# First trips of the projection loops and of the main loop's output part written out ahead of the register loops, on the four compute engines

A Trainium2 kernel in raw Bass, reviewed for correctness before it was run.

## The reference

~~~python
import numpy as np
import jax
import jax.numpy as jnp
def _softmax(x, axis=-1):
    return jax.nn.softmax(x, axis=axis)
def _gelu(x):
    return jax.nn.gelu(x, approximate=True)
def _silu(x):
    return jax.nn.silu(x)
def _sigmoid(x):
    return jax.nn.sigmoid(x)
def _layernorm(x, axis=-1, eps=1e-05):
    m = jnp.mean(x, axis=axis, keepdims=True)
    v = jnp.var(x, axis=axis, keepdims=True)
    return (x - m) / jnp.sqrt(v + eps)
def _scatter_add(tgt, idx, src, axis=0):
    return tgt.at[idx].add(src)
def _segment_sum(src, seg, n):
    return jax.ops.segment_sum(src, seg, n)
kernel_name = 'mk_prb_d1_jaxref_r4_8a2246'
def setup_inputs(seed: int=0):
    np.random.seed(seed)
    _w = jnp.asarray
    def _L0_attn_setup():
        import jax, jax.numpy as jnp
        import numpy as np
        import math
        EMBED_DIM = 256
        NUM_HEADS = 16
        HEAD_DIM = EMBED_DIM // NUM_HEADS
        MAX_POS = 128
        SPARSE_TOPK = 32
        B, T = (8, 128)
        key = jax.random.key(seed)
        ks = jax.random.split(key, 12)
        s = 1.0 / math.sqrt(EMBED_DIM)
        inp = {'x': jax.random.normal(ks[0], (B, T, EMBED_DIM), dtype=jnp.float32), 'Wq': jax.random.uniform(ks[1], (EMBED_DIM, EMBED_DIM), jnp.float32, -s, s), 'bq': jax.random.uniform(ks[2], (EMBED_DIM,), jnp.float32, -s, s), 'Wk': jax.random.uniform(ks[3], (EMBED_DIM, EMBED_DIM), jnp.float32, -s, s), 'bk': jax.random.uniform(ks[4], (EMBED_DIM,), jnp.float32, -s, s), 'Wv': jax.random.uniform(ks[5], (EMBED_DIM, EMBED_DIM), jnp.float32, -s, s), 'bv': jax.random.uniform(ks[6], (EMBED_DIM,), jnp.float32, -s, s), 'Wo': jax.random.uniform(ks[7], (EMBED_DIM, EMBED_DIM), jnp.float32, -s, s), 'bo': jax.random.uniform(ks[8], (EMBED_DIM,), jnp.float32, -s, s), 'head_gates': jnp.ones((NUM_HEADS,), dtype=jnp.float32), 'rel_bias': 0.02 * jax.random.normal(ks[9], (2 * MAX_POS - 1, NUM_HEADS), dtype=jnp.float32)}
        return inp
    _L0_attn_in = _L0_attn_setup()
    def _L0_ffn_setup():
        import jax, jax.numpy as jnp
        import numpy as np
        import math
        D_IN = 256
        FEATURES = (1024, 1024, 256)
        BATCH, SEQ = (8, 512)
        def _conn_dense(kernel_bool, x):
            w = jnp.where(kernel_bool, jnp.float32(1.0), jnp.float32(-1.0))
            return x @ w
        key = jax.random.key(seed)
        kx, kk0, kk1, kk2 = jax.random.split(key, 4)
        x = jax.random.normal(kx, (BATCH, SEQ, D_IN), dtype=jnp.float32)
        k0 = jax.random.randint(kk0, (2 * D_IN, FEATURES[0]), 0, 2).astype(jnp.bool_)
        k1 = jax.random.randint(kk1, (FEATURES[0], FEATURES[1]), 0, 2).astype(jnp.bool_)
        k2 = jax.random.randint(kk2, (FEATURES[1], FEATURES[2]), 0, 2).astype(jnp.bool_)
        s0 = jnp.asarray(1.0 / math.sqrt(2 * D_IN), dtype=jnp.float32)
        s1 = jnp.asarray(1.0 / math.sqrt(FEATURES[0]), dtype=jnp.float32)
        s2 = jnp.asarray(1.0 / math.sqrt(FEATURES[1]), dtype=jnp.float32)
        return {'x': x, 'k0': k0, 'k1': k1, 'k2': k2, 's0': s0, 's1': s1, 's2': s2}
    _L0_ffn_in = _L0_ffn_setup()
    _d = {'L0_attn_x': _L0_attn_in['x'], 'L0_attn_Wq': _L0_attn_in['Wq'], 'L0_attn_bq': _L0_attn_in['bq'], 'L0_attn_Wk': _L0_attn_in['Wk'], 'L0_attn_bk': _L0_attn_in['bk'], 'L0_attn_Wv': _L0_attn_in['Wv'], 'L0_attn_bv': _L0_attn_in['bv'], 'L0_attn_Wo': _L0_attn_in['Wo'], 'L0_attn_bo': _L0_attn_in['bo'], 'L0_attn_head_gates': _L0_attn_in['head_gates'], 'L0_attn_rel_bias': _L0_attn_in['rel_bias'], 'L0_ffn_k0': _L0_ffn_in['k0'], 'L0_ffn_k1': _L0_ffn_in['k1'], 'L0_ffn_k2': _L0_ffn_in['k2'], 'L0_ffn_s0': _L0_ffn_in['s0'], 'L0_ffn_s1': _L0_ffn_in['s1'], 'L0_ffn_s2': _L0_ffn_in['s2']}
    _x0 = _d['L0_attn_x']
    _d['L0_attn_x'] = jax.random.normal(jax.random.fold_in(jax.random.key(seed), 1), (8, 1024, 256), dtype=_x0.dtype)
    del _x0
    return _d
def reference(L0_attn_x, L0_attn_Wq, L0_attn_bq, L0_attn_Wk, L0_attn_bk, L0_attn_Wv, L0_attn_bv, L0_attn_Wo, L0_attn_bo, L0_attn_head_gates, L0_attn_rel_bias, L0_ffn_k0, L0_ffn_k1, L0_ffn_k2, L0_ffn_s0, L0_ffn_s1, L0_ffn_s2):
    def _L0_attn_ref(x, Wq, bq, Wk, bk, Wv, bv, Wo, bo, head_gates, rel_bias):
        import jax, jax.numpy as jnp
        import numpy as np
        import math
        EMBED_DIM = 256
        NUM_HEADS = 16
        HEAD_DIM = EMBED_DIM // NUM_HEADS
        MAX_POS = 128
        SPARSE_TOPK = 32
        B, T = (8, 128)
        Bb, Tt, C = x.shape
        H, D = (NUM_HEADS, HEAD_DIM)
        q = (x @ Wq.T + bq).reshape(Bb, Tt, H, D).transpose(0, 2, 1, 3)
        k = (x @ Wk.T + bk).reshape(Bb, Tt, H, D).transpose(0, 2, 1, 3)
        v = (x @ Wv.T + bv).reshape(Bb, Tt, H, D).transpose(0, 2, 1, 3)
        scores = jnp.einsum('bhqd,bhkd->bhqk', q, k) / math.sqrt(D)
        idx = jnp.arange(Tt)
        rel = idx[None, :] - idx[:, None] + (MAX_POS - 1)
        pos_bias = rel_bias[rel].transpose(2, 0, 1)[None]
        scores = scores + pos_bias
        if SPARSE_TOPK > 0:
            topk_vals, _ = jax.lax.top_k(scores, SPARSE_TOPK)
            thresh = topk_vals[..., -1:]
            scores = jnp.where(scores >= thresh, scores, -jnp.inf)
        weights = jax.nn.softmax(scores, axis=-1)
        gated = weights * head_gates[None, :, None, None]
        attn_out = jnp.einsum('bhqk,bhkd->bhqd', gated, v)
        attn_out = attn_out.transpose(0, 2, 1, 3).reshape(Bb, Tt, C)
        return attn_out @ Wo.T + bo
    def _L0_ffn_ref(x, k0, k1, k2, s0, s1, s2):
        import jax, jax.numpy as jnp
        import numpy as np
        import math
        D_IN = 256
        FEATURES = (1024, 1024, 256)
        BATCH, SEQ = (8, 512)
        def _conn_dense(kernel_bool, x):
            w = jnp.where(kernel_bool, jnp.float32(1.0), jnp.float32(-1.0))
            return x @ w
        h = jnp.concatenate([x, -x], axis=-1)
        h = s0 * _conn_dense(k0, h)
        h = jax.nn.relu(h) * 2
        h = s1 * _conn_dense(k1, h)
        h = jax.nn.relu(h) * 2
        h = s2 * _conn_dense(k2, h)
        return h
    x = L0_attn_x
    xn = _layernorm(x, axis=-1)
    x = x + _L0_attn_ref(xn, L0_attn_Wq, L0_attn_bq, L0_attn_Wk, L0_attn_bk, L0_attn_Wv, L0_attn_bv, L0_attn_Wo, L0_attn_bo, L0_attn_head_gates, L0_attn_rel_bias) + _L0_ffn_ref(xn, L0_ffn_k0, L0_ffn_k1, L0_ffn_k2, L0_ffn_s0, L0_ffn_s1, L0_ffn_s2)
    return x
_drawn_inputs = setup_inputs
def setup_inputs(seed=0):
    import zlib
    import numpy as np
    out = dict(_drawn_inputs(seed))
    spreads = {'L0_attn_head_gates': (1.0, 0.6)}
    factors = {'L0_attn_bq': 26.107,
     'L0_attn_bk': 200.0,
     'L0_attn_bv': 6.925,
     'L0_attn_bo': 3.562,
     'L0_attn_rel_bias': 99.78,
     'L0_attn_Wq': 3.508}
    for name, (base, spread) in spreads.items():
        noise = np.random.default_rng([zlib.crc32(name.encode()), seed]).standard_normal(out[name].shape)
        drawn = base * np.exp(spread * noise) if base else spread * noise
        out[name] = jnp.asarray(drawn.astype(out[name].dtype))
    for name, factor in factors.items():
        out[name] = (out[name] * factor).astype(out[name].dtype)
    return out
~~~

## The kernel before

This version passed the check below.

Parts that the change does not touch are left out, as marked.

~~~python
from contextlib import ExitStack
import concourse.bass as bass
from concourse import mybir
ALU = mybir.AluOpType
ACT = mybir.ActivationFunctionType
AX = mybir.AxisListType
F32 = mybir.dt.float32
BF16 = mybir.dt.bfloat16
I32 = mybir.dt.int32
U8 = mybir.dt.uint8
P = 128
B, T, C = 8, 1024, 256
H, D = 16, 16
MAX_POS = 128
NREL = 2 * MAX_POS - 1
TOPK = 32
HID = 1024
KT = C // P
HT = HID // P
QT = T // P
TILES = B * T // P
PER = 4
GROUPS = B * H * QT // PER
BODIES = B * H // 2
LAG_O = H
NCH = 16
CH = T // NCH
CAND = NCH * 8
VC = D + 1
LOW = -3.0e38
EPS = 1e-5
HALF_ULP = 2.0 ** -24 * (1 + 2.0 ** -20)
TINY = 1e-38
BAND = 5 * P
GLEN = 768
PAIRS = ((0, 0), (1, 0), (2, 0), (0, 1), (1, 1), (0, 2))
ROWS = D * len(PAIRS)
R_LEFT, R_RIGHT = ROWS + 3, ROWS + 9
FB_STEPS = 8
N_FF, N_FFO = 9, 11
def build(nc, x, wq, wk, wv, wo, bq, bk, bv, bo, gates, relb, k0, k1, k2, s0, s1, s2, out):
    x_t = x.rearrange("b (n p) c -> (b n) p c", p=P)
    out_t = out.rearrange("b (n p) c -> (b n) p c", p=P)
    q_d = nc.dram_tensor("q_parts", (B * H, 3, D, T), BF16).ap()
    k_d = nc.dram_tensor("k_parts", (B * H, 3, D, T), BF16).ap()
    v_d = nc.dram_tensor("v_rows", (B * H, P, QT, VC), F32).ap()
    xt_d = nc.dram_tensor("xn_cols", (TILES, P, KT * P), F32).ap()
    g_d = nc.dram_tensor("bias_line", (H, 3, GLEN), BF16).ap()
    c_d = nc.dram_tensor("bias_const", (H, 9, T), BF16).ap()
    y_d = nc.dram_tensor("ffn_rows", (TILES, P, C), F32).ap()
    with ExitStack() as ctx:
        def sb(name, shape, dt):
            return ctx.enter_context(nc.sbuf_tensor(name, shape, dt))
        def sem(name):
            return ctx.enter_context(nc.semaphore(name))
        ps_s = ctx.enter_context(nc.psum_tensor("ps_s", [P, 2, T], F32))
        ps_t = ctx.enter_context(nc.psum_tensor("ps_t", [P, T], F32))
        ps_o = ctx.enter_context(nc.psum_tensor("ps_o", [P, 512], F32))
        ps_f = ctx.enter_context(nc.psum_tensor("ps_f", [P, 512], F32))
# ... lines 60 to 174 left out
        top_step = sem("top_step")
        ln_step = sem("ln_step")
        thresh_set = sem("thresh_set")
        sign_set = sem("sign_set")
# ... lines 179 to 199 left out
        o_set = sem("o_set")
        o_out = sem("o_out")
        def ff_base(i, with_o):
            return i * N_FFO + (N_FF - N_FFO) * LAG_O if with_o else i * N_FF
        FF_TAIL = ff_base(BODIES, True) - 2 * (BODIES - LAG_O)
        def group(i, p, lag):
            return (i, p - lag) if p >= lag else (i - 1, p - lag + 4)
        def steps(i, p, first, tail):
            if tail:
                return False, p < 1, p < 2, p < 3
            return True, not first or p >= 1, not first or p >= 2, not first or p >= 3
        def whole(eng, body, tail):
            body(0, True, False)
            with eng.Fori(1, LAG_O) as i:
                body(i, False, False)
            with eng.Fori(LAG_O, BODIES) as i:
                body(i, False, True)
            tail()
        def store_chunk(sp, i, u):
            n = 2 * i + u
            sp.wait_ge(xnt_set, n + 1)
            sp.dma_start(xt_d[bass.ds(8 * i + 4 * u, 4)].rearrange("j p c -> p j c"),
                         xnt[u].rearrange("p j k q -> p j (k q)")).then_inc(xnt_out, 16)
            for z, dram in ((0, q_d), (1, k_d)):
                sp.wait_ge(part3_set, 2 * n + z + 1)
                for m in range(2):
                    for r in range(3):
                        sp.dma_start(dram[bass.ds(16 * i + 8 * m, 8), r, :, 512 * u:512 * (u + 1)],
                                     parts[z][:, r, m, :]).then_inc(parts_out[z], 16)
            sp.wait_ge(vout_set, n + 1)
            sp.dma_start(v_d[bass.ds(16 * i, H), :, 4 * u:4 * u + 4, :].rearrange("h p j c -> p h (j c)"),
                         v_out.rearrange("p h j c -> p h (j c)")).then_inc(vout_out, 16)
        block = ctx.enter_context(nc.Block())
        @block.sync
        def _(sp):
            for dst, src in ((line[:, 129:129 + NREL], relb), (line[:, 129 + NREL:129 + 2 * NREL], relb),
                             (qk_b[:, 0:2], bq), (qk_b[:, 2:4], bk),
                             (bv_r[:, :], bass.AP(bv.tensor, bv.offset, [[0, P], [1, C]])),
                             (bo_r[:, :], bass.AP(bo.tensor, bo.offset, [[0, P], [1, C]])),
                             (gate_r[:, :], bass.AP(gates.tensor, gates.offset, [[0, P], [1, H]])),
                             (s_r[:, 0:1], bass.AP(s0.tensor, s0.offset, [[0, P], [1, 1]])),
                             (s_r[:, 1:2], bass.AP(s1.tensor, s1.offset, [[0, P], [1, 1]])),
                             (s_r[:, 2:3], bass.AP(s2.tensor, s2.offset, [[0, P], [1, 1]]))):
                sp.dma_start(dst, src).then_inc(small_in, 16)
            for dst, src in ((w_q, wq), (w_k, wk), (w_v, wv), (w_o[:, :, :], wo)):
                sp.dma_start(dst, src.rearrange("(k p) n -> p k n", p=P)).then_inc(proj_in, 16)
            def load_chunk(i, u):
                sp.dma_start(xa[u], x_t[bass.ds(8 * i + 4 * u, 4)].rearrange("j p c -> p j c")
                             ).then_inc(xa_in[u], 16)
            load_chunk(0, 0)
            load_chunk(0, 1)
            with sp.Fori(0, B - 1) as i:
                for u in range(2):
                    sp.wait_ge(xa_free, 2 * i + u + 1)
                    load_chunk(i + 1, u)
                    store_chunk(sp, i, u)
            for u in range(2):
                store_chunk(sp, B - 1, u)
            for dst, src in ((k0_u, k0), (k1_u, k1), (k2_u, k2)):
                sp.dma_start(dst, src.rearrange("(k p) n -> p k n", p=P)).then_inc(bits_in, 16)
            sp.wait_ge(line_step, 9)
            sp.dma_start(g_d, line_p).then_inc(line_out, 16)
            for z in range(4):
                sp.dma_start(c_d[:, :, 256 * z:256 * (z + 1)], const9).then_inc(line_out, 16)
            sp.wait_ge(line_out, 80)
            sp.wait_ge(xnt_out, 16 * 2 * B)
            for z in range(2):
                sp.wait_ge(parts_out[z], 96 * 2 * B)
            sp.wait_ge(vout_out, 16 * 2 * B)
            sp.sem_inc(a_done, 1)
            sp.wait_ge(a_done, 5)
            def load_qk(i, b):
# ... lines 272 to 276 left out
                for dst, src in ((q_hat[b][0:48, :], qs[0]), (q_hat[b][48:80, :], qs[0, 0:2]),
# ... lines 278 to 280 left out
                                 (k_hat[b][ROWS:R_RIGHT, :], c_d[bass.ds(i % H, 1)][0])):
                    sp.dma_start(dst, src).then_inc(qk_in[b], 16)
            def load_v(i, b):
                bh = (i // H) * 2 * H + (i % H) + b * H
                sp.dma_start(v_hat[b][:, 0:QT * VC], v_d[bass.ds(bh, 1)][0].rearrange("p a c -> p (a c)")
                             ).then_inc(v_in[b], 16)
            def body(i, first, with_o, first_o=False):
                if not first:
                    sp.wait_ge(score_ps, 16 * i - 8)
# ... lines 290 to 292 left out
                gs = g_d[bass.ds(i % H, 1)]
                sp.dma_start(bias[:, :, :], bass.AP(gs.tensor, gs.offset, [[1, P], [GLEN, 3], [1, BAND]])
                             ).then_inc(bias_in, 16)
                load_qk(i, 1)
# ... lines 297 to 304 left out
                if with_o:
                    if not first_o:
                        sp.wait_ge(o_set, i - LAG_O)
                        sp.dma_start(out_t[bass.ds(i - LAG_O - 1, 1)][0], o_row[:, :]).then_inc(o_out, 16)
                    sp.wait_ge(y_out, 16 * i)
                    sp.dma_start(y_in[:, :], y_d[bass.ds(i - LAG_O, 1)][0]).then_inc(y_in_s, 16)
                if not first:
                    sp.wait_ge(pv_ps, 4 * i - 2)
# ... lines 313 to 315 left out
                load_v(i, 1)
            body(0, True, False)
            with sp.Fori(1, LAG_O) as i:
                body(i, False, False)
            body(LAG_O, False, True, True)
            with sp.Fori(LAG_O + 1, BODIES) as i:
                body(i, False, True)
            sp.wait_ge(y_set, BODIES)
            sp.dma_start(y_d[BODIES - 1], y_row[:, :]).then_inc(y_out, 16)
            sp.wait_ge(o_set, BODIES - LAG_O)
            sp.dma_start(out_t[BODIES - LAG_O - 1], o_row[:, :]).then_inc(o_out, 16)
            sp.wait_ge(y_out, 16 * BODIES)
            with sp.Fori(BODIES - LAG_O, BODIES) as n:
                sp.wait_ge(o_set, n)
                sp.dma_start(y_in[:, :], y_d[bass.ds(n, 1)][0]).then_inc(y_in_s, 16)
                sp.wait_ge(o_set, n + 1)
                sp.dma_start(out_t[bass.ds(n, 1)][0], o_row[:, :]).then_inc(o_out, 16)
            sp.wait_ge(o_out, 16 * TILES)
        @block.tensor
        def _(pe):
            pe.wait_ge(consts_set, 1)
            pe.wait_ge(proj_in, 64)
            with pe.Fori(0, B) as i:
                for u in range(2):
                    n = 2 * i + u
                    pe.wait_ge(xn_set, n + 1)
                    pe.wait_ge(xnt_set, n)
                    for j in range(4):
                        for kt in range(KT):
                            mm = pe.transpose(ps_s[:, 0, (2 * j + kt) * P:(2 * j + kt + 1) * P],
                                              xn[:, j, kt * P:(kt + 1) * P], ident[:, :])
                    mm.then_inc(xnt_ps, 1)
                    pe.wait_ge(xnt_set, n + 1)
                    for z, w, ps in ((0, w_q, ps_s[:, 1, :]), (1, w_k, ps_t[:, :])):
                        pe.wait_ge(full_set, 2 * n)
                        for m in range(2):
                            for kt in range(KT):
                                mm = pe.matmul(ps[:, 512 * m:512 * (m + 1)], w[:, kt, m * P:(m + 1) * P],
                                               xnt[u][:, :, kt, :], start=(kt == 0), stop=(kt == KT - 1))
                        mm.then_inc(proj_ps, 1)
                    pe.wait_ge(vtmp_set, 2 * n)
                    for j in range(4):
                        dst = (ps_o if j < 2 else ps_f)[:, (j % 2) * C:(j % 2 + 1) * C]
                        for kt in range(KT):
                            mm = pe.matmul(dst, xnt[u][:, j, kt, :], w_v[:, kt, :],
                                           start=(kt == 0), stop=(kt == KT - 1))
                        if j % 2:
                            mm.then_inc(vproj_ps, 1)
            pe.wait_ge(vtmp_set, 4 * B)
            pe.wait_ge(full_set, 4 * B)
            pe.sem_inc(a_done, 1)
            pe.wait_ge(a_done, 5)
            def score_tile(i, p, j, first):
                b, iq, slot = p // 2, (p % 2) * PER + j, j % 2
                if not first or p or j >= 2:
                    pe.wait_ge(score_set, 16 * i + 4 * p + j - 1)
                for half in range(2):
                    lo, hi = 4 * half, 4 * half + 4
                    regions = ((R_LEFT, lo, min(hi, iq - 3)),
                               (ROWS, max(lo, iq - 3), min(hi, iq + 2)),
                               (R_RIGHT, max(lo, iq + 2), hi))
                    regions = [r for r in regions if r[1] < r[2]]
                    band = [r for r in regions if r[0] == ROWS]
                    for n, (rows, a, z) in enumerate(regions):
                        mm = pe.matmul(ps_s[:, slot, a * P:z * P], q_hat[b][0:rows, iq * P:(iq + 1) * P],
                                       k_hat[b][0:rows, a * P:z * P], start=(n == 0),
                                       stop=(not band and n == len(regions) - 1), skip_group_check=True)
                    for _, a, z in band:
                        off = (a - iq + 3) * P
                        for r in range(3):
                            mm = pe.matmul(ps_s[:, slot, a * P:z * P], exch[:, :],
                                           bias[:, r, off:off + (z - a) * P], start=False,
                                           stop=(r == 2), skip_group_check=True)
                mm.then_inc(score_ps, 1)
            def pv(i, p):
                b = p // 2
# ... lines 392 to 394 left out
                for kb in range(QT):
                    s = kb % 4
                    mm = pe.matmul(ps_o[32 * s:32 * s + 32, :], v_hat[b][:, kb * VC:kb * VC + 32],
                                   probs_t[:, kb, :], start=(kb < 4), stop=(kb >= 4),
                                   skip_group_check=True)
                mm.then_inc(pv_ps, 1)
            def pv_rows(i, p):
                pe.wait_ge(pv_set, 4 * i + p + 1)
                for j in range(PER):
                    mm = pe.transpose(ps_o[:, j * P:(j + 1) * P], o_cols[:, j * P:(j + 1) * P], ident[:, :])
                mm.then_inc(pvt_ps, 1)
            def flag_sum(i, p):
                pe.wait_ge(flag_set, 4 * i + p + 1)
                pe.wait_ge(trans_set, 16 * i + 4 * p)
                pe.matmul(ps_t[0:1, 0:5], ones[:, :], flags[:, :], start=True, stop=True).then_inc(flag_ps, 1)
            def trans_tile(i, p, j):
                t = 16 * i + 4 * p + j
# ... lines 412 to 416 left out
                for kb in range(QT):
                    mm = pe.transpose(ps_t[:, kb * P:(kb + 1) * P], probs[:, j, kb * P:(kb + 1) * P],
                                      ident[:, :])
                mm.then_inc(trans_ps, 1)
            def ff_stage(base, k, half=None):
                if half != 1:
# ... lines 423 to 450 left out
                if half != 0:
                    mm.then_inc(ff_ps, 1)
            def period(i, p, first=False, tail=False, with_o=False):
                do_s, _, do_m, do_v = steps(i, p, first, tail)
                base = ff_base(i, with_o)
# ... lines 456 to 470 left out
                if do_s:
# ... lines 472 to 475 left out
                    elif with_o:
                        pe.wait_ge(arow_set, i - LAG_O + 1)
                        ff_stage(base, 9)
                if do_m:
# ... lines 480 to 492 left out
                if do_m:
                    trans_tile(*group(i, p, 2), 2)
                    trans_tile(*group(i, p, 2), 3)
            def body(i, first, with_o):
                for p in range(4):
                    period(i, p, first=first, with_o=with_o)
            def tail():
                for p in range(3):
                    period(BODIES, p, tail=True)
                with pe.Fori(BODIES - LAG_O, BODIES) as n:
                    pe.wait_ge(arow_set, n + 1)
                    base = 2 * n + FF_TAIL - 9
                    ff_stage(base, 9)
                    ff_stage(base, 10)
            pe.wait_ge(w_set, 1)
            whole(pe, body, tail)
        @block.scalar
        def _(act):
            act.wait_ge(consts_set, 1)
            act.wait_ge(small_in, 160)
            act.mul(bq4[:, :], qk_b[:, 0:2], 0.25)
            with act.Fori(0, B) as i:
                for u in range(2):
                    n = 2 * i + u
                    act.wait_ge(mv_set, n + 1)
                    act.wait_ge(rstd_set, n)
                    act.activation(std[:, :], mv[:, :, 1], ACT.Sqrt, bias=eps_t[:, :]).then_inc(std_set, 1)
                    act.wait_ge(xnt_ps, n + 1)
                    act.wait_ge(xnt_out, 16 * n)
                    act.copy(xnt[u].rearrange("p j k q -> p (j k q)"), ps_s[:, 0, :]).then_inc(xnt_set, 1)
                    for z, ps in ((0, ps_s[:, 1, :]), (1, ps_t[:, :])):
                        act.wait_ge(proj_ps, 2 * n + z + 1)
                        act.wait_ge(rest_set, 2 * n)
                        for m in range(2):
                            ins = act.activation(full[z][:, 512 * m:512 * (m + 1)],
                                                 ps[:, 512 * m:512 * (m + 1)], ACT.Identity,
                                                 bias=(bq4 if z == 0 else qk_b)[:, 2 * z + m:2 * z + m + 1],
                                                 scale=0.25 if z == 0 else 1.0)
                        ins.then_inc(full_set, 1)
                        act.wait_ge(full_set, 2 * n + z + 1)
                        act.wait_ge(parts_out[z], 96 * n)
                        act.copy(parts[z][:, 0].rearrange("p m t -> p (m t)"), full[z]
                                 ).then_inc(part1_set, 1)
                        act.wait_ge(rest_set, 2 * n + z + 1)
                        act.copy(parts[z][:, 1].rearrange("p m t -> p (m t)"), rest).then_inc(part2_set, 1)
            act.wait_ge(part2_set, 4 * B)
            act.sem_inc(a_done, 1)
            act.wait_ge(a_done, 5)
            def sign(i, p, j):
                slot = 4 * (p % 2) + j
                if j % 2 == 0:
                    act.wait_ge(thresh_set, 8 * i + 2 * p + j // 2 + 1)
                act.activation(signs[:, slot, :], scores[:, slot, :], ACT.Sign,
                               bias=neg_t[:, slot:slot + 1], accum_out=counts[:, slot:slot + 1]
                               ).then_inc(sign_set, 1)
            def flag_rows(i, p):
                act.wait_ge(sign_set, 16 * i + 4 * p + 4)
                act.activation(flags[:, 0:4], counts[:, 4 * (p % 2):4 * (p % 2) + 4], ACT.Relu, scale=2.0,
                               bias=flag_b[:, :], accum_out=flags[:, 4:5]).then_inc(flag_set, 1)
            def flag_ints(i, p, g0):
                act.wait_ge(flag_ps, 4 * i + p + 1)
                if not g0:
                    act.wait_ge(signs_final, 4 * i + p)
                act.copy(flags_i[:, :], ps_t[0:1, 0:5]).then_inc(flag_read, 1)
            def exp(i, p, j, g0):
                slot = 4 * (p % 2) + j
                if not g0:
                    act.wait_ge(trans_ps, 16 * i + 4 * p + j - 3)
                act.activation(probs[:, j, :], scores[:, slot, :], ACT.Exp, bias=neg_m[:, slot:slot + 1]
                               ).then_inc(exp_set, 1)
            def copy_scores(i, p, j, early):
                act.wait_ge(score_ps, 16 * i + 4 * p + j + 1)
                if j == 0 and not early:
                    act.wait_ge(signs_final, 4 * i + p - 1)
                    act.wait_ge(exp_set, 16 * i + 4 * p - 4)
                act.copy(scores[:, 4 * (p % 2) + j, :], ps_s[:, j % 2, :]).then_inc(score_set, 1)
            def copy_trans(i, p, j, g0):
                act.wait_ge(trans_ps, 16 * i + 4 * p + j + 1)
                if j == 0 and not g0:
                    act.wait_ge(pv_ps, 4 * i + p)
                act.activation(probs_t[:, :, j * P:(j + 1) * P],
                               ps_t[:, :].rearrange("p (k q) -> p k q", k=QT), ACT.Relu
                               ).then_inc(trans_set, 1)
            def copy_pv(i, p, g0):
                act.wait_ge(pv_ps, 4 * i + p + 1)
                if not g0:
                    act.wait_ge(pvt_ps, 4 * i + p)
                act.copy(o_cols[:, :], ps_o[:, :]).then_inc(pv_set, 1)
            def ff_copy(base, k, i=None):
                act.wait_ge(ff_ps, base + k + 1)
# ... lines 583 to 592 left out
                else:
                    act.wait_ge(o_set, i)
                    ins = act.copy(p_out[:, :], ps_f[:, 0:C])
                ins.then_inc(ff_set, 1)
            def period(i, p, first=False, tail=False, with_o=False):
                do_s, do_t, do_m, do_v = steps(i, p, first, tail)
                base = ff_base(i, with_o)
# ... lines 600 to 634 left out
                if do_s:
                    if p < 3:
                        ff_copy(base, (2, 4, 7)[p])
                    elif with_o:
                        ff_copy(base, 10, i - LAG_O)
                if do_m:
                    copy_trans(*gm, 3, g0m)
            def body(i, first, with_o):
                for p in range(4):
                    period(i, p, first=first, with_o=with_o)
            def tail():
                for p in range(3):
                    period(BODIES, p, tail=True)
                with act.Fori(BODIES - LAG_O, BODIES) as n:
                    base = 2 * n + FF_TAIL - 9
                    ff_copy(base, 9)
                    ff_copy(base, 10, n)
            whole(act, body, tail)
        @block.vector
        def _(dve):
            dve.wait_ge(small_in, 160)
            dve.wait_ge(consts_set, 1)
            dve.tensor_scalar(line[:, 0:129], zeros[:, 0:129], line[:, 129:130], None, ALU.add)
            dve.tensor_scalar(line[:, 639:GLEN], zeros[:, 0:GLEN - 639], line[:, 638:639], None, ALU.add
                              ).then_inc(line_step, 1)
            dve.wait_ge(line_step, 1)
            dve.tensor_copy(line_p[:, 0], line).then_inc(line_step, 1)
            dve.wait_ge(line_step, 2)
            dve.tensor_tensor(line_r, line, line_p[:, 0], ALU.subtract).then_inc(line_step, 1)
            dve.wait_ge(line_step, 3)
            dve.tensor_copy(line_p[:, 1], line_r).then_inc(line_step, 1)
            dve.wait_ge(line_step, 4)
            dve.tensor_tensor(line_p[:, 2], line_r, line_p[:, 1], ALU.subtract).then_inc(line_step, 1)
            dve.wait_ge(line_step, 5)
            for r in range(3):
                dve.tensor_scalar(const9[:, r], zeros, line_p[:, r, 0:1], None, ALU.add)
                dve.tensor_scalar(const9[:, 3 + r], zeros, line_p[:, r, 0:1], None, ALU.subtract)
                ins = dve.tensor_scalar(const9[:, 6 + r], zeros, line_p[:, r, GLEN - 1:GLEN], None, ALU.add)
            ins.then_inc(line_step, 4)
            with dve.Fori(0, B) as i:
                for u in range(2):
                    n = 2 * i + u
                    dve.sem_clear(ln_step)
                    dve.wait_ge(xa_in[u], 16 * i + 16)
                    for j in range(4):
                        ins = dve.bn_stats(stats[:, j, :], xa[u][:, j, :])
                    ins.then_inc(ln_step, 1)
                    dve.wait_ge(ln_step, 1)
                    for j in range(4):
                        ins = dve.bn_aggr(mv[:, j, :], stats[:, j, :])
                    ins.then_inc(mv_set, 1)
                    dve.wait_ge(std_set, n + 1)
                    dve.reciprocal(rstd[:, :], std[:, :]).then_inc(rstd_set, 1)
                    dve.wait_ge(rstd_set, n + 1)
                    dve.wait_ge(xnt_ps, n)
                    for j in range(4):
                        ins = dve.tensor_scalar(xn[:, j, :], xa[u][:, j, :], mv[:, j, 0:1],
                                                rstd[:, j:j + 1], ALU.subtract, ALU.mult)
                    ins.then_inc(xn_set, 1)
                    dve.wait_ge(xn_set, n + 1)
                    dve.sem_inc(xa_free, 1)
                    for z in range(2):
                        dve.wait_ge(part1_set, 2 * n + z + 1)
                        dve.wait_ge(part3_set, 2 * n + z)
                        dve.tensor_tensor(rest, full[z], parts[z][:, 0].rearrange("p m t -> p (m t)"),
                                          ALU.subtract).then_inc(rest_set, 1)
                        dve.wait_ge(vproj_ps, 2 * n + z + 1)
                        dve.wait_ge(vout_set, n)
                        dve.tensor_tensor(v_tmp[:, 2 * z:2 * z + 2, :],
                                          (ps_f if z else ps_o)[:, :].rearrange("p (j c) -> p j c", j=2),
                                          bv_r[:, :].rearrange("p (o c) -> p o c", o=1).to_broadcast([P, 2, C]),
                                          ALU.add).then_inc(vtmp_set, 1)
                        dve.wait_ge(part2_set, 2 * n + z + 1)
                        dve.tensor_tensor(parts[z][:, 2].rearrange("p m t -> p (m t)"), rest,
                                          parts[z][:, 1].rearrange("p m t -> p (m t)"), ALU.subtract
                                          ).then_inc(part3_set, 1)
            dve.wait_ge(bits_in, 48)
            dve.tensor_tensor(w_0[:, :, :], k0_u[:, 0:2], k0_u[:, 2:4], ALU.subtract).then_inc(w0_diff, 1)
            dve.wait_ge(w0_diff, 1)
            dve.wait_ge(part3_set, 4 * B)
            dve.sem_inc(a_done, 1)
            dve.wait_ge(a_done, 5)
            def thresholds(i, p, x2):
                slots = [4 * (p % 2) + 2 * x2 + y for y in range(2)]
                dve.wait_ge(score_set, 16 * i + 4 * p + 2 * x2 + 2)
                dve.wait_ge(thresh_set, 8 * i + 2 * p + x2)
                dve.sem_inc(went_on, 1)
                dve.sem_clear(top_step)
                for y, slot in enumerate(slots):
                    row = scores[:, slot, :].rearrange("p (a c e) -> p c a e", c=NCH, e=2)
                    for c in range(NCH):
                        ins = dve.max(cand[:, y, 8 * c:8 * c + 8], row[:, c])
                    ins.then_inc(top_step, 1)
                done = 2
                for r in range(TOPK // 8):
# ... lines 730 to 740 left out
                dve.wait_ge(top_step, done)
                dve.tensor_scalar(neg_m[:, s:s + 2], best[:, :, 0], -1.0, None, ALU.mult)
                last = best[:, :, TOPK - 1]
                dve.tensor_scalar(abs_t[:, :], last, HALF_ULP, TINY, ALU.mult, ALU.max).then_inc(top_step, 1)
                dve.wait_ge(top_step, done + 1)
                dve.scalar_tensor_tensor(out=abs_t2[:, :], in0=last, scalar=-HALF_ULP, in1=abs_t[:, :],
                                         op0=ALU.mult, op1=ALU.max).then_inc(top_step, 1)
                dve.wait_ge(top_step, done + 2)
                dve.tensor_tensor(neg_t[:, s:s + 2], abs_t2[:, :], last, ALU.subtract).then_inc(thresh_set, 1)
            def full_search(i, p, j):
                slot = 4 * (p % 2) + j
# ... lines 752 to 782 left out
            def normalise(i, p, g0):
# ... lines 784 to 786 left out
                dve.tensor_reduce(o_sum[:, :, :],
                                  ps_o[:, :].rearrange("p (j s c) -> p j s c", j=PER, s=4)[:, :, :, 0:VC]
                                  .rearrange("p j s c -> p j c s"), AX.X, ALU.add).then_inc(osum_set, 1)
                dve.wait_ge(osum_set, 4 * i + p + 1)
                dve.reciprocal(o_rz[:, :], o_sum[:, :, D]).then_inc(orz_set, 1)
            def period(i, p, first=False, tail=False, with_o=False):
                _, do_t, do_m, do_v = steps(i, p, first, tail)
                if do_t:
# ... lines 795 to 799 left out
                if do_t:
                    thresholds(*group(i, p, 1), 1)
            def body(i, first, with_o):
                for p in range(4):
                    period(i, p, first=first, with_o=with_o)
            def tail():
                for p in range(3):
                    period(BODIES, p, tail=True)
            whole(dve, body, tail)
        @block.gpsimd
        def _(pool):
            pool.memset(ident[:, :], 0.0)
            pool.memset(exch[:, :], 0.0)
            pool.memset(ones[:, :], 1.0)
            pool.memset(eps_t[:, :], EPS)
            pool.memset(flag_b[:, :], 2.0 * (T - 2 * TOPK) - 3.0)
            pool.memset(flat_at[:, 5200:5200 + 256], 0.0)
            pool.memset(v_out[:, :, :, D:VC], 1.0)
            for b in range(2):
                pool.memset(q_hat[b][:, :], 1.0)
                pool.memset(v_hat[b][:, QT * VC:], 0.0).then_inc(pool_step, 1)
            pool.wait_ge(pool_step, 2)
            pool.affine_select(out=ident[:, :], in_=ident[:, :], compare_op=ALU.not_equal, fill=1.0,
                               base=0, pattern=[[-1, P]], channel_multiplier=1)
            pool.affine_select(out=exch[:, :], in_=exch[:, :], compare_op=ALU.not_equal, fill=1.0,
                               base=1 - P, pattern=[[1, P]], channel_multiplier=1).then_inc(pool_step, 1)
            pool.wait_ge(pool_step, 3)
            pool.sem_inc(consts_set, 1)
            pool.wait_ge(small_in, 160)
            for c, (s, f) in enumerate(((0, 4.0), (1, 4.0), (1, -2.0), (2, 2.0), (2, -1.0))):
                ins = pool.tensor_scalar(s_m[:, c:c + 1], s_r[:, s:s + 1], f, None, ALU.mult)
            ins.then_inc(pool_step, 1)
            with pool.Fori(0, B) as i:
                for u in range(2):
                    n = 2 * i + u
                    pool.wait_ge(vtmp_set, 2 * n + 2)
                    pool.wait_ge(vout_out, 16 * n)
                    for j in range(4):
                        ins = pool.tensor_tensor(
                            v_out[:, :, j, 0:D], v_tmp[:, j, :].rearrange("p (h d) -> p h d", h=H),
                            gate_r[:, :].rearrange("p (h o) -> p h o", o=1).to_broadcast([P, H, D]), ALU.mult)
                    ins.then_inc(vout_set, 1)
            pool.wait_ge(vout_set, 2 * B)
            pool.wait_ge(bits_in, 48)
            pool.wait_ge(pool_step, 4)
            pool.tensor_scalar(w_1[:, :, :], k1_u, s_m[:, 1:2], s_m[:, 2:3], ALU.mult, ALU.add)
            pool.tensor_scalar(w_2[:, :, :], k2_u, s_m[:, 3:4], s_m[:, 4:5], ALU.mult, ALU.add
                               ).then_inc(pool_step, 1)
            pool.wait_ge(w0_diff, 1)
            pool.tensor_scalar(w_0[:, :, :], w_0[:, :, :], s_m[:, 0:1], None, ALU.mult).then_inc(pool_step, 1)
            pool.wait_ge(pool_step, 6)
            pool.sem_inc(w_set, 1)
            pool.sem_inc(a_done, 1)
            pool.wait_ge(a_done, 5)
            def mask(i, p, j):
                slot = 4 * (p % 2) + j
                if j == 0:
                    pool.wait_ge(signs_final, 4 * i + p + 1)
                pool.wait_ge(exp_set, 16 * i + 4 * p + j + 1)
                pool.tensor_tensor(probs[:, j, :], probs[:, j, :], signs[:, slot, :], ALU.mult
                                   ).then_inc(masked, 1)
            def attn_rows(i, p):
                pool.wait_ge(orz_set, 4 * i + p + 1)
                tile = ((i // H) % 2) * H + 4 * p
                pool.tensor_tensor(attn[:, bass.ds(tile, PER), bass.ds((i % H) * D, D)], o_sum[:, :, 0:D],
                                   o_rz[:, :].rearrange("p (j o) -> p j o", o=1).to_broadcast([P, PER, D]),
                                   ALU.mult).then_inc(attn_set, 1)
            def take_row(n, groups):
                pool.wait_ge(attn_set, groups)
                pool.tensor_copy(a_row[:, :], attn[:, bass.ds(n % (2 * H), 1), :].rearrange("p o c -> p (o c)")
                                 ).then_inc(arow_set, 1)
            def out_row(n, evacuated):
                pool.wait_ge(ff_set, evacuated)
                pool.wait_ge(y_in_s, 16 * n + 16)
                pool.wait_ge(o_out, 16 * n)
                pool.tensor_tensor(o_row[:, :], p_out[:, :], y_in[:, :], ALU.add).then_inc(o_set, 1)
            def period(i, p, first=False, tail=False, with_o=False):
                do_s, _, do_m, do_v = steps(i, p, first, tail)
                base = ff_base(i, with_o)
                if do_v:
                    attn_rows(*group(i, p, 3))
                if do_s and p == 0:
                    pool.wait_ge(x_in, 32 * i + 32)
                    pool.wait_ge(y_set, i)
                    pool.tensor_tensor(xb[:, :], x_row[:, :], bo_r[:, :], ALU.add).then_inc(xb_set, 1)
                if do_m:
                    for j in range(PER):
# ... lines 887 to 889 left out
                if do_s and p == 3:
                    pool.wait_ge(ff_set, base + N_FF)
                    pool.wait_ge(xb_set, i + 1)
                    pool.wait_ge(y_out, 16 * i)
                    pool.tensor_tensor(y_row[:, :], f_out[:, :], xb[:, :], ALU.add).then_inc(y_set, 1)
                    if with_o:
                        out_row(i - LAG_O, base + N_FFO)
            def body(i, first, with_o):
                for p in range(4):
                    period(i, p, first=first, with_o=with_o)
# ... lines 900 to 906 left out
def kernel(L0_attn_x, L0_attn_Wq, L0_attn_bq, L0_attn_Wk, L0_attn_bk, L0_attn_Wv, L0_attn_bv, L0_attn_Wo,
# ... lines 908 to 926 left out
    aps = {n: nc.dram_tensor(f"in_{n}", a.shape, mybir.dt.from_np(a.dtype), kind="ExternalInput").ap()
           for n, a in arrays.items()}
    out = nc.dram_tensor("out", (B, T, C), F32, kind="ExternalOutput").ap()
# ... lines 930 to 933 left out
~~~

## The change

The change splits the first trip off two kinds of register loop. A helper `chunks` emits the two chunks of trip 0 as straight-line code and then loops over trips 1 to B-1, for TensorE, ScalarE, VectorE and GpSimd. `whole` emits body LAG_O, the first one that produces output rows, before looping over the rest, as the sync engine already does. The work, its order and all semaphore counts are meant to stay as they were.

~~~diff
--- before.py
+++ after.py
@@ -211,9 +211,10 @@
         def whole(eng, body, tail):
             body(0, True, False)
             with eng.Fori(1, LAG_O) as i:
                 body(i, False, False)
-            with eng.Fori(LAG_O, BODIES) as i:
+            body(LAG_O, False, True)
+            with eng.Fori(LAG_O + 1, BODIES) as i:
                 body(i, False, True)
             tail()
         def store_chunk(sp, i, u):
             n = 2 * i + u
@@ -228,8 +229,14 @@
                                      parts[z][:, r, m, :]).then_inc(parts_out[z], 16)
             sp.wait_ge(vout_set, n + 1)
             sp.dma_start(v_d[bass.ds(16 * i, H), :, 4 * u:4 * u + 4, :].rearrange("h p j c -> p h (j c)"),
                          v_out.rearrange("p h j c -> p h (j c)")).then_inc(vout_out, 16)
+        def chunks(eng, chunk):
+            for u in range(2):
+                chunk(0, u)
+            with eng.Fori(1, B) as i:
+                for u in range(2):
+                    chunk(i, u)
         block = ctx.enter_context(nc.Block())
         @block.sync
         def _(sp):
             for dst, src in ((line[:, 129:129 + NREL], relb), (line[:, 129 + NREL:129 + 2 * NREL], relb),
@@ -334,34 +341,34 @@
         @block.tensor
         def _(pe):
             pe.wait_ge(consts_set, 1)
             pe.wait_ge(proj_in, 64)
-            with pe.Fori(0, B) as i:
-                for u in range(2):
-                    n = 2 * i + u
-                    pe.wait_ge(xn_set, n + 1)
-                    pe.wait_ge(xnt_set, n)
-                    for j in range(4):
+            def chunk(i, u):
+                n = 2 * i + u
+                pe.wait_ge(xn_set, n + 1)
+                pe.wait_ge(xnt_set, n)
+                for j in range(4):
+                    for kt in range(KT):
+                        mm = pe.transpose(ps_s[:, 0, (2 * j + kt) * P:(2 * j + kt + 1) * P],
+                                          xn[:, j, kt * P:(kt + 1) * P], ident[:, :])
+                mm.then_inc(xnt_ps, 1)
+                pe.wait_ge(xnt_set, n + 1)
+                for z, w, ps in ((0, w_q, ps_s[:, 1, :]), (1, w_k, ps_t[:, :])):
+                    pe.wait_ge(full_set, 2 * n)
+                    for m in range(2):
                         for kt in range(KT):
-                            mm = pe.transpose(ps_s[:, 0, (2 * j + kt) * P:(2 * j + kt + 1) * P],
-                                              xn[:, j, kt * P:(kt + 1) * P], ident[:, :])
-                    mm.then_inc(xnt_ps, 1)
-                    pe.wait_ge(xnt_set, n + 1)
-                    for z, w, ps in ((0, w_q, ps_s[:, 1, :]), (1, w_k, ps_t[:, :])):
-                        pe.wait_ge(full_set, 2 * n)
-                        for m in range(2):
-                            for kt in range(KT):
-                                mm = pe.matmul(ps[:, 512 * m:512 * (m + 1)], w[:, kt, m * P:(m + 1) * P],
-                                               xnt[u][:, :, kt, :], start=(kt == 0), stop=(kt == KT - 1))
-                        mm.then_inc(proj_ps, 1)
-                    pe.wait_ge(vtmp_set, 2 * n)
-                    for j in range(4):
-                        dst = (ps_o if j < 2 else ps_f)[:, (j % 2) * C:(j % 2 + 1) * C]
-                        for kt in range(KT):
-                            mm = pe.matmul(dst, xnt[u][:, j, kt, :], w_v[:, kt, :],
-                                           start=(kt == 0), stop=(kt == KT - 1))
-                        if j % 2:
-                            mm.then_inc(vproj_ps, 1)
+                            mm = pe.matmul(ps[:, 512 * m:512 * (m + 1)], w[:, kt, m * P:(m + 1) * P],
+                                           xnt[u][:, :, kt, :], start=(kt == 0), stop=(kt == KT - 1))
+                    mm.then_inc(proj_ps, 1)
+                pe.wait_ge(vtmp_set, 2 * n)
+                for j in range(4):
+                    dst = (ps_o if j < 2 else ps_f)[:, (j % 2) * C:(j % 2 + 1) * C]
+                    for kt in range(KT):
+                        mm = pe.matmul(dst, xnt[u][:, j, kt, :], w_v[:, kt, :],
+                                       start=(kt == 0), stop=(kt == KT - 1))
+                    if j % 2:
+                        mm.then_inc(vproj_ps, 1)
+            chunks(pe, chunk)
             pe.wait_ge(vtmp_set, 4 * B)
             pe.wait_ge(full_set, 4 * B)
             pe.sem_inc(a_done, 1)
             pe.wait_ge(a_done, 5)
@@ -510,32 +517,32 @@
         def _(act):
             act.wait_ge(consts_set, 1)
             act.wait_ge(small_in, 160)
             act.mul(bq4[:, :], qk_b[:, 0:2], 0.25)
-            with act.Fori(0, B) as i:
-                for u in range(2):
-                    n = 2 * i + u
-                    act.wait_ge(mv_set, n + 1)
-                    act.wait_ge(rstd_set, n)
-                    act.activation(std[:, :], mv[:, :, 1], ACT.Sqrt, bias=eps_t[:, :]).then_inc(std_set, 1)
-                    act.wait_ge(xnt_ps, n + 1)
-                    act.wait_ge(xnt_out, 16 * n)
-                    act.copy(xnt[u].rearrange("p j k q -> p (j k q)"), ps_s[:, 0, :]).then_inc(xnt_set, 1)
-                    for z, ps in ((0, ps_s[:, 1, :]), (1, ps_t[:, :])):
-                        act.wait_ge(proj_ps, 2 * n + z + 1)
-                        act.wait_ge(rest_set, 2 * n)
-                        for m in range(2):
-                            ins = act.activation(full[z][:, 512 * m:512 * (m + 1)],
-                                                 ps[:, 512 * m:512 * (m + 1)], ACT.Identity,
-                                                 bias=(bq4 if z == 0 else qk_b)[:, 2 * z + m:2 * z + m + 1],
-                                                 scale=0.25 if z == 0 else 1.0)
-                        ins.then_inc(full_set, 1)
-                        act.wait_ge(full_set, 2 * n + z + 1)
-                        act.wait_ge(parts_out[z], 96 * n)
-                        act.copy(parts[z][:, 0].rearrange("p m t -> p (m t)"), full[z]
-                                 ).then_inc(part1_set, 1)
-                        act.wait_ge(rest_set, 2 * n + z + 1)
-                        act.copy(parts[z][:, 1].rearrange("p m t -> p (m t)"), rest).then_inc(part2_set, 1)
+            def chunk(i, u):
+                n = 2 * i + u
+                act.wait_ge(mv_set, n + 1)
+                act.wait_ge(rstd_set, n)
+                act.activation(std[:, :], mv[:, :, 1], ACT.Sqrt, bias=eps_t[:, :]).then_inc(std_set, 1)
+                act.wait_ge(xnt_ps, n + 1)
+                act.wait_ge(xnt_out, 16 * n)
+                act.copy(xnt[u].rearrange("p j k q -> p (j k q)"), ps_s[:, 0, :]).then_inc(xnt_set, 1)
+                for z, ps in ((0, ps_s[:, 1, :]), (1, ps_t[:, :])):
+                    act.wait_ge(proj_ps, 2 * n + z + 1)
+                    act.wait_ge(rest_set, 2 * n)
+                    for m in range(2):
+                        ins = act.activation(full[z][:, 512 * m:512 * (m + 1)],
+                                             ps[:, 512 * m:512 * (m + 1)], ACT.Identity,
+                                             bias=(bq4 if z == 0 else qk_b)[:, 2 * z + m:2 * z + m + 1],
+                                             scale=0.25 if z == 0 else 1.0)
+                    ins.then_inc(full_set, 1)
+                    act.wait_ge(full_set, 2 * n + z + 1)
+                    act.wait_ge(parts_out[z], 96 * n)
+                    act.copy(parts[z][:, 0].rearrange("p m t -> p (m t)"), full[z]
+                             ).then_inc(part1_set, 1)
+                    act.wait_ge(rest_set, 2 * n + z + 1)
+                    act.copy(parts[z][:, 1].rearrange("p m t -> p (m t)"), rest).then_inc(part2_set, 1)
+            chunks(act, chunk)
             act.wait_ge(part2_set, 4 * B)
             act.sem_inc(a_done, 1)
             act.wait_ge(a_done, 5)
             def sign(i, p, j):
@@ -670,45 +677,45 @@
                 dve.tensor_scalar(const9[:, r], zeros, line_p[:, r, 0:1], None, ALU.add)
                 dve.tensor_scalar(const9[:, 3 + r], zeros, line_p[:, r, 0:1], None, ALU.subtract)
                 ins = dve.tensor_scalar(const9[:, 6 + r], zeros, line_p[:, r, GLEN - 1:GLEN], None, ALU.add)
             ins.then_inc(line_step, 4)
-            with dve.Fori(0, B) as i:
-                for u in range(2):
-                    n = 2 * i + u
-                    dve.sem_clear(ln_step)
-                    dve.wait_ge(xa_in[u], 16 * i + 16)
-                    for j in range(4):
-                        ins = dve.bn_stats(stats[:, j, :], xa[u][:, j, :])
-                    ins.then_inc(ln_step, 1)
-                    dve.wait_ge(ln_step, 1)
-                    for j in range(4):
-                        ins = dve.bn_aggr(mv[:, j, :], stats[:, j, :])
-                    ins.then_inc(mv_set, 1)
-                    dve.wait_ge(std_set, n + 1)
-                    dve.reciprocal(rstd[:, :], std[:, :]).then_inc(rstd_set, 1)
-                    dve.wait_ge(rstd_set, n + 1)
-                    dve.wait_ge(xnt_ps, n)
-                    for j in range(4):
-                        ins = dve.tensor_scalar(xn[:, j, :], xa[u][:, j, :], mv[:, j, 0:1],
-                                                rstd[:, j:j + 1], ALU.subtract, ALU.mult)
-                    ins.then_inc(xn_set, 1)
-                    dve.wait_ge(xn_set, n + 1)
-                    dve.sem_inc(xa_free, 1)
-                    for z in range(2):
-                        dve.wait_ge(part1_set, 2 * n + z + 1)
-                        dve.wait_ge(part3_set, 2 * n + z)
-                        dve.tensor_tensor(rest, full[z], parts[z][:, 0].rearrange("p m t -> p (m t)"),
-                                          ALU.subtract).then_inc(rest_set, 1)
-                        dve.wait_ge(vproj_ps, 2 * n + z + 1)
-                        dve.wait_ge(vout_set, n)
-                        dve.tensor_tensor(v_tmp[:, 2 * z:2 * z + 2, :],
-                                          (ps_f if z else ps_o)[:, :].rearrange("p (j c) -> p j c", j=2),
-                                          bv_r[:, :].rearrange("p (o c) -> p o c", o=1).to_broadcast([P, 2, C]),
-                                          ALU.add).then_inc(vtmp_set, 1)
-                        dve.wait_ge(part2_set, 2 * n + z + 1)
-                        dve.tensor_tensor(parts[z][:, 2].rearrange("p m t -> p (m t)"), rest,
-                                          parts[z][:, 1].rearrange("p m t -> p (m t)"), ALU.subtract
-                                          ).then_inc(part3_set, 1)
+            def chunk(i, u):
+                n = 2 * i + u
+                dve.sem_clear(ln_step)
+                dve.wait_ge(xa_in[u], 16 * i + 16)
+                for j in range(4):
+                    ins = dve.bn_stats(stats[:, j, :], xa[u][:, j, :])
+                ins.then_inc(ln_step, 1)
+                dve.wait_ge(ln_step, 1)
+                for j in range(4):
+                    ins = dve.bn_aggr(mv[:, j, :], stats[:, j, :])
+                ins.then_inc(mv_set, 1)
+                dve.wait_ge(std_set, n + 1)
+                dve.reciprocal(rstd[:, :], std[:, :]).then_inc(rstd_set, 1)
+                dve.wait_ge(rstd_set, n + 1)
+                dve.wait_ge(xnt_ps, n)
+                for j in range(4):
+                    ins = dve.tensor_scalar(xn[:, j, :], xa[u][:, j, :], mv[:, j, 0:1],
+                                            rstd[:, j:j + 1], ALU.subtract, ALU.mult)
+                ins.then_inc(xn_set, 1)
+                dve.wait_ge(xn_set, n + 1)
+                dve.sem_inc(xa_free, 1)
+                for z in range(2):
+                    dve.wait_ge(part1_set, 2 * n + z + 1)
+                    dve.wait_ge(part3_set, 2 * n + z)
+                    dve.tensor_tensor(rest, full[z], parts[z][:, 0].rearrange("p m t -> p (m t)"),
+                                      ALU.subtract).then_inc(rest_set, 1)
+                    dve.wait_ge(vproj_ps, 2 * n + z + 1)
+                    dve.wait_ge(vout_set, n)
+                    dve.tensor_tensor(v_tmp[:, 2 * z:2 * z + 2, :],
+                                      (ps_f if z else ps_o)[:, :].rearrange("p (j c) -> p j c", j=2),
+                                      bv_r[:, :].rearrange("p (o c) -> p o c", o=1).to_broadcast([P, 2, C]),
+                                      ALU.add).then_inc(vtmp_set, 1)
+                    dve.wait_ge(part2_set, 2 * n + z + 1)
+                    dve.tensor_tensor(parts[z][:, 2].rearrange("p m t -> p (m t)"), rest,
+                                      parts[z][:, 1].rearrange("p m t -> p (m t)"), ALU.subtract
+                                      ).then_inc(part3_set, 1)
+            chunks(dve, chunk)
             dve.wait_ge(bits_in, 48)
             dve.tensor_tensor(w_0[:, :, :], k0_u[:, 0:2], k0_u[:, 2:4], ALU.subtract).then_inc(w0_diff, 1)
             dve.wait_ge(w0_diff, 1)
             dve.wait_ge(part3_set, 4 * B)
@@ -828,18 +835,18 @@
             pool.wait_ge(small_in, 160)
             for c, (s, f) in enumerate(((0, 4.0), (1, 4.0), (1, -2.0), (2, 2.0), (2, -1.0))):
                 ins = pool.tensor_scalar(s_m[:, c:c + 1], s_r[:, s:s + 1], f, None, ALU.mult)
             ins.then_inc(pool_step, 1)
-            with pool.Fori(0, B) as i:
-                for u in range(2):
-                    n = 2 * i + u
-                    pool.wait_ge(vtmp_set, 2 * n + 2)
-                    pool.wait_ge(vout_out, 16 * n)
-                    for j in range(4):
-                        ins = pool.tensor_tensor(
-                            v_out[:, :, j, 0:D], v_tmp[:, j, :].rearrange("p (h d) -> p h d", h=H),
-                            gate_r[:, :].rearrange("p (h o) -> p h o", o=1).to_broadcast([P, H, D]), ALU.mult)
-                    ins.then_inc(vout_set, 1)
+            def chunk(i, u):
+                n = 2 * i + u
+                pool.wait_ge(vtmp_set, 2 * n + 2)
+                pool.wait_ge(vout_out, 16 * n)
+                for j in range(4):
+                    ins = pool.tensor_tensor(
+                        v_out[:, :, j, 0:D], v_tmp[:, j, :].rearrange("p (h d) -> p h d", h=H),
+                        gate_r[:, :].rearrange("p (h o) -> p h o", o=1).to_broadcast([P, H, D]), ALU.mult)
+                ins.then_inc(vout_set, 1)
+            chunks(pool, chunk)
             pool.wait_ge(vout_set, 2 * B)
             pool.wait_ge(bits_in, 48)
             pool.wait_ge(pool_step, 4)
             pool.tensor_scalar(w_1[:, :, :], k1_u, s_m[:, 1:2], s_m[:, 2:3], ALU.mult, ALU.add)
~~~

## The check

The check is the build for the chip, then a run in the instruction-level simulator with its race detector on. The run must end, and the outputs must be finite and agree with the reference within bounds. The ways it can end:

A. it passes
B. a data race: two accesses to the same memory (SBUF, PSUM or DRAM) that nothing orders, a PSUM bank conflict among them
C. a semaphore race: a wait that different increments can meet, or an increment or clear that is not ordered with a wait and can change what the wait sees
D. deadlock or hang: instructions wait on each other for ever, whether the build finds the cycle, the simulator stops, or the run times out
E. NaN or inf turns up in an output or on the way
F. wrong values: finite, but they differ from the reference by more than the check allows
G. a read of memory that was never written or still holds another tile's data, or an access out of bounds
H. the build refuses the kernel: no space, an operand or instruction that the hardware rules do not allow, or a check of the builder such as low-precision accumulation
I. the chip stops the program with an error

## The review, before the run

**Trip counts.** `chunks` runs `chunk(0, 0)` and `chunk(0, 1)`, then `eng.Fori(1, B)`. That is 2 + 7·2 = 16 chunks, as before, with n = 0..15 in order. `whole` runs body 0, bodies 1..15, body 16, then `Fori(LAG_O + 1, BODIES)` for 17..127. That is 1 + 15 + 1 + 111 = 128 bodies. The closing waits (`vtmp_set, 4 * B`, `part2_set, 4 * B`, `vout_set, 2 * B`) still match.

**Sync engine against the others.** SP is unchanged. It stores chunks 0..15 in the same order and already peels body 16 with `body(LAG_O, False, True, True)`. No engine now executes an order different from the one its partners expect, so no new wait cycle appears.

**Feed-forward counts at the seam.** With Python integers, `ff_base(16, True)` is 16·11 − 2·16 = 144. Bodies 0..15 produced 16·9 = 144 stages. Body 17 starts at 187 − 32 = 155 = 144 + 11, so the peeled body joins both neighbours.

**Output buffers in body 16.**
- `p_out`: ScalarE waits `o_set` for 0 at the first row, which is right because GpSimd has read nothing yet.
- `o_row`: GpSimd waits `o_out` for 16·0, `y_in_s` for 16, and `ff_set` for 155.
- `y_in`: SP fills it after `y_out` reaches 256. Its next fill, in body 17, follows `o_set` ≥ 1.

**Zero waits as immediates.** `pe.wait_ge(xnt_set, n)` and similar lines now carry a constant 0. The passing version already emitted such waits: `pool.wait_ge(y_set, i)` with i = 0, and `thresh_set` at 8·0 in `thresholds`.

**Chunk buffers, across the new seam between chunk 1 and chunk 2.** If anything relied on a loop back edge, it would show here.
- `stats` and `mv`: VectorE has passed `std_set, n + 1` and `xn_set, n + 1` before the next chunk rewrites them.
- `xn`: rewritten only after `xnt_ps, n`.
- `rest`: rewritten only after `part3_set, 2 * n + z`, the last reader.
- `full`: ScalarE waits `rest_set, 2 * n`, covering both halves of the previous chunk.
- `parts`: `parts_out[z], 96 * n`; six DMAs of 16 per chunk make 96.
- `xnt[u]`: `xnt_out, 16 * n`, plus `xnt_ps, n + 1`, which follows all earlier TensorE readers.
- `v_tmp` by `vout_set, n`; `v_out` by `vout_out, 16 * n`.
- PSUM: `ps_s[:, 0]` by `xnt_set, n`; `ps_s[:, 1]` and `ps_t` by `full_set, 2 * n`; `ps_o` and `ps_f` by `vtmp_set, 2 * n`.

All are explicit semaphores with absolute counts, so none depends on a branch.

**Clear of `ln_step`.** VectorE alone clears, increments and waits on it. Each clear follows the wait for 1 from the previous chunk. At chunk 0 nothing has touched it.

**Python scoping.** Inside each `chunk`, `mm`, `ins`, `n`, `dst`, `z` and `ps` are assigned before use. Nothing visible after the old loops reads their leftover values. The moved statements are textually the same, including `start`/`stop`, scales and bias columns.

**Integer indices.** `attn[:, bass.ds(tile, PER), ...]` was already built with integers in body 0, and SP already used integer `bass.ds(i - LAG_O, 1)`. `take_row` with n = 0 gives `bass.ds(0, 1)`, an ordinary slice.

**Numerics and initialisation.** No operand, dtype or order of summation changes. `v_out`'s ones column, the constants and the zero tails are still set before `consts_set`.

**Least trust.** One more copy of the whole body is emitted on each of the four compute engines, including the hidden control flow around `full_search`. If each copy holds a register or another builder resource for good, the build could run out. The old code already emitted three full copies plus a three-period tail without trouble, so one more is a small risk. The hidden `with_o` lines might also treat an integer differently, but only plain arithmetic is visible.

Chances: A 93%, B 1%, C 1.5%, D 1%, E 0.3%, F 0.7%, G 0.3%, H 2%, I 0.2%.

Forecast: A

## The result

The version passed the check.

## Which parts matter

Each of these was run through the same check:

- the change without its part at lines 338 to 363 (from `with pe.Fori(0, B) as i:`) of the kernel before: passed the check
- the change without its part at lines 514 to 537 (from `with act.Fori(0, B) as i:`) of the kernel before: passed the check
- the change without its part at lines 674 to 710 (from `with dve.Fori(0, B) as i:`) of the kernel before: passed the check

## Why

**Every trip still runs once and in order.** `chunks` emits `chunk(0, 0)` and `chunk(0, 1)`, then `with eng.Fori(1, B) as i:` runs 14 more, so n runs 0 to 15 as before. `whole` emits body 0, bodies 1 to 15, `body(LAG_O, False, True)`, and bodies 17 to 63, which is 64 in all, since `BODIES = B * H // 2` is 64. The closing waits, such as `pe.wait_ge(vtmp_set, 4 * B)`, therefore need no change.

**The feed-forward numbering joins at the seam.** `ff_base(16, True)` is 176 − 32 = 144, and bodies 0 to 15 make 16 · 9 = 144 stages. Body 16 adds 11, and `ff_base(17, True)` is 187 − 32 = 155. The formula takes a Python integer as well as a loop register.

**Chunk buffers are ordered by absolute counts, not by a loop edge.** Moving the first loop edge from before chunk 0 to before chunk 2 therefore changes no ordering.
- `xn` is rewritten after `dve.wait_ge(xnt_ps, n)`.
- `rest` is rewritten after `dve.wait_ge(part3_set, 2 * n + z)`. That third part itself waits for `part2_set`, so both readers are done.
- `parts` waits for `parts_out[z]` at 96 · n, and each chunk posts six DMAs of 16. A chunk's DMAs are issued only after its own `part3_set`, so only one chunk's transfers fill that count at a time.
- `std` is rewritten after `act.wait_ge(rstd_set, n)`. `xa[u]` is reloaded only after `xa_free`, which VectorE raises after `dve.wait_ge(xn_set, n + 1)`.
- PSUM is reused after `xnt_set, n`, `full_set, 2 * n` and `vtmp_set, 2 * n`.

**The sync engine still matches.** SP already had body 16 written out, and it is unchanged. GpSimd's `out_row(0, 155)` waits for `y_in_s` at 16, which SP's load in body 16 supplies. SP reloads `y_in` only after `o_set` reaches 1.

**Left-out runs.** Putting back the register loop on TensorE, on ScalarE, or on VectorE each passed. An engine may thus enter its loop at chunk 0 while its partners have chunks 0 and 1 written out. This agrees with the counts, not the form of the code, doing the ordering.

**Slips that would break it (not run).**
- Keeping `Fori(LAG_O, BODIES)` beside the new line would run body 16 twice. In the second copy, waits such as `act.wait_ge(score_ps, 16 * i + 4 * p + j + 1)` would already be met, so a copy could read `ps_s` unordered with its refill.
- Writing `body(LAG_O, False, False)` would drop output row 0. In SP's body 17, `sp.wait_ge(o_set, i - LAG_O)`, a wait for 1, stands before the second `y_in` load. In GpSimd's body 17, the wait for `y_in_s` at 32 stands before the first `o_set` increment. SP could not pass its wait without GpSimd, and GpSimd could not raise `o_set` without SP. The feed-forward numbering would also be off by two, since `ff_base(17, True)` stays 155.

**What is not settled.** No run left out GpSimd's chunk part, the new line in `whole`, or more than one part at once. GpSimd's own call of `whole` and much of the `period` bodies are on omitted lines, so for those the pass itself is the evidence. Nothing shown measures time, so whether any copy is worth its instructions is open.

## On a chip

The pass shows ordering and values in the simulator; no run on a chip is shown. The extra straight-line copies lengthen the instruction streams, and the Trainium skill's "Advanced Engine Details and Errata" gives an instruction cache of 32 KiB (128 KiB on TensorE) in 16 KiB lines, so the speed on a chip is open.

## The review in hindsight

The forecast was right. The step that decided it was the walk across "the new seam between chunk 1 and chunk 2", where each buffer and PSUM region that it listed was tied to a wait on an absolute count. The worked sums 144 and 155 then closed the seam in `whole`. The three runs with one engine's loop restored fit that reading.

One number was wrong and two small gaps remain. The review counted 128 bodies, with 111 in the last loop; `BODIES = B * H // 2` is 64, so the count is 1 + 15 + 1 + 47, and each body still runs once. The walk skipped `std`, `rstd` and `xa`, which `rstd_set`, `xn_set` and `xa_free` close in the same way. The review also cited "`thresh_set` at 8·0 in `thresholds`" as a zero wait already emitted, but the only visible call passes `x2` = 1, which waits for at least 1. The other example, `pool.wait_ge(y_set, i)` with i = 0, is a visible line of GpSimd's `period` and carries the point alone.

The place given least trust, room for one more copy of the body, was a fair choice, since the omitted lines could hide a builder limit. It did not bind.

## What to carry to other kernels

When a first trip is split off a register loop, count the trips on every engine and evaluate each base formula on both sides of the seam. Then check that every reuse across the new loop edge is ordered by something other than the loop edge, such as a semaphore with an absolute count. The engines here did not all have to be split at the same place: the check also passed with TensorE, ScalarE or VectorE singly left in the old loop.
